# A change to a kernel

A Trainium2 kernel in raw Bass. Each change is traced through the code before it is run; then its result is given, and at the end why.

## The inputs

From the reference program:

~~~python
kernel_name = 'mk_gnn_resnorm_d4_gnn_r16_01fff4'
~~~

The reference program's inputs, by name, type and shape:

~~~text
x: float32 [6250, 128]
src: int32 [100000]
dst: int32 [100000]
edge_attr_3: float32 [100000, 3]
edge_weight: float32 [100000]
L0_gnn_W_att_w: float32 [128, 128]
L0_gnn_W_att_b: float32 [128]
L0_gnn_W1_w: float32 [128, 128]
L0_gnn_W1_b: float32 [128]
L0_gnn_W2_w: float32 [128, 128]
L0_gnn_W2_b: float32 [128]
L0_gnn_a: float32 [256, 1]
L1_gnn_Wq: float32 [128, 128]
L1_gnn_Wk: float32 [128, 128]
L1_gnn_Wv: float32 [128, 128]
L1_gnn_We: float32 [3, 4]
L1_gnn_Wo: float32 [128, 128]
L1_gnn_bo: float32 [128]
L1_gnn_Wm: float32 [256, 128]
L1_gnn_bm: float32 [128]
L2_gnn_We1: float32 [256, 64]
L2_gnn_be1: float32 [64]
L2_gnn_We2: float32 [64, 64]
L2_gnn_be2: float32 [64]
L2_gnn_Wn1: float32 [192, 128]
L2_gnn_bn1: float32 [128]
L2_gnn_Wn2: float32 [128, 128]
L2_gnn_bn2: float32 [128]
L3_gnn_W1: float32 [128, 128]
L3_gnn_b1: float32 [128]
L3_gnn_W2: float32 [128, 128]
L3_gnn_b2: float32 [128]
~~~

## The kernel

This version passes the check below. Parts that the changes do not touch are left out, as marked.

~~~python
import concourse.bass as bass
from concourse import mybir
from contextlib import ExitStack
F32 = mybir.dt.float32
BF16 = mybir.dt.bfloat16
I32 = mybir.dt.int32
U32 = mybir.dt.uint32
ALU = mybir.AluOpType
ACT = mybir.ActivationFunctionType
AX = mybir.AxisListType
P = 128
D = 128
N, E = 6250, 100000
ET = -(-E // P)
BT = 4
NT = -(-N // (P * BT)) * BT
NB = NT // BT
NP = NT * P
G = 4
RING = 4
USED = -(-N // P)
STEPS = -(-(ET + USED - 1) // (G * RING)) * G * RING
GROUPS = STEPS // G
ITERS = GROUPS // RING
SB = -(-STEPS // P)
COLS = SB * P
CG = 8
CRING = 12
CSLOTS = CG * CRING
# ... lines 30 to 33 left out
AW = 132
H, HD = 4, 32
EH = 64
PAD_DST = 1 << 20
SORT = 8 * P
SORT_TILES = SORT
KEY_TOP = 1 << 30
KEY_BITS = 13
KEY_PAD = 511.75
SCALE = float(HD) ** -0.5
# ... lines 44 to 46 left out
    def __init__(self, eng, sem, base=0):
        self.eng, self.sem, self.base, self.n = eng, sem, base, 0
# ... lines 49 to 51 left out
    def wait(self):
        self.eng.wait_ge(self.sem, self.base + self.n)
# ... lines 54 to 63 left out
def build(nc, x, edge_i, edge_f, W_att_w, W_att_b, W1_w, W1_b, W2_w, W2_b, a_vec,
# ... lines 65 to 67 left out
    with ctx:
        def sb(name, shape, dt=F32):
            return ctx.enter_context(nc.sbuf_tensor(name, shape, dt))
        early, early_sems = ExitStack(), []
        def sem(name, early_only=True):
            if early_only and early_sems is not None:
                early_sems.append(early.enter_context(nc.semaphore(name)))
                return early_sems[-1]
# ... lines 76 to 82 stand in the diff
        t4 = dram("table_gcn2", [NP, D])
        sorted_dram = dram("sorted_dram", [SORT_TILES, P])
        step2_slot_dram = nc.dram_tensor("step2_slot_dram", [COLS], I32, kind="Internal").ap()
        step2_node_dram = nc.dram_tensor("step2_node_dram", [COLS], I32, kind="Internal").ap()
# ... lines 87 to 94 left out
        ring = arena[:, NT * 3 * D // 2:NT * 3 * D // 2 + RING * G * 2 * D].rearrange("p (s d) -> p s d", s=RING * G)
        conv_ring = arena[:, 0:CSLOTS * D]
        ROW2 = 3 * EH // 2
        at = [CSLOTS * ROW2]
        mlp_ring = arena[:, 0:at[0]].bitcast(BF16)
        def arena_rows(words, rows=P):
# ... lines 101 to 106 left out
        dst_score = look[:, 0:NT, :].rearrange("p t c -> p (t c)").bitcast(F32)[:, 0:NP]
        dis = sb("dis", [P, NT])
        neg_max = sb("neg_max", [P, NT + G - 1])
# ... lines 110 to 116 stand in the diff
        ew_now = sb("ew_now", [P, RING * CG])
        bias_now = sb("bias_now", [P, RING, G * H])
        hot = sb("hot", [P, RING, G, P], BF16)
        hotf = sb("hotf", [P, RING, G, P])
        hotT = sb("hotT", [P, RING, G * P], BF16)
        wide = sb("wide", [P, RING, G, AW])
        lg = sb("lg", [P, RING, 2, G * H])
        small = sb("small", [P, RING, 8 * G])
        junk = sb("junk", [P, 2, G * D])
        put_i = sb("put_i", [P, RING, G], I32)
        iota_i = sb("iota_i", [P, P], I32)
        iota = sb("iota", [P, P])
        iota_b = sb("iota_b", [P, P], BF16)
        ident = sb("ident", [P, P])
        ident_b = sb("ident_b", [P, P], BF16)
# ... lines 132 to 137 stand in the diff
        eps = sb("eps", [P, 1])
# ... lines 139 to 164 left out
        ringf = ring[:, :, :].rearrange("p a b -> p (a b)")
        tA, tB, tC, tX, tN, tY = (ringf[:, n * BT * D:(n + 1) * BT * D].rearrange("p (t d) -> p t d", t=BT) for n in range(6))
        tT0 = ringf[:, 6 * BT * D:6 * BT * D + BT * AW].rearrange("p (t c) -> p t c", t=BT)
# ... lines 168 to 174 left out
        last_i = key[0:1, 0:ET].bitcast(I32)
        tabf = tab[:, :, :].rearrange("p t c -> p (t c)")
# ... lines 177 to 191 left out
        rel2 = tabf[:, keep:keep + COLS]
        dst2_t = tabf[:, keep + COLS:keep + 2 * COLS].bitcast(I32)
        pair = [ctx.enter_context(nc.psum_tensor(f"pair{n}", [P, 1024], F32)) for n in range(4)]
# ... lines 195 to 202 stand in the diff
        zeros2 = wide[0:1, :, :, :].rearrange("p a b c -> p (a b c)")[:, P + 2 * CG * EH:2 * P + 3 * CG * EH].bitcast(BF16)[:, 0:512]
        hot8 = hotf[:, :, :, :].rearrange("p a b c -> p (a b c)").rearrange("p (k u e) -> p k u e", k=2, u=CG)
        step_slot = hot[:, :, :, :].rearrange("p a b c -> p (a b c)").bitcast(I32)[0:1, 0:STEPS]
        step_offset = hotT[:, :, :].rearrange("p a b -> p (a b)").bitcast(I32)[0:1, 0:STEPS]
        zeros = wide[0:1, 0, :, :].rearrange("p u c -> p (u c)").bitcast(BF16)[:, 0:512]
        slot_i = sb("slot_i", [P, SB], I32)
        rounds = sem("gather_rounds", False)
        gathered = [sem(f"gathered{g}", False) for g in range(RING)]
        conv_gathered = [sem(f"conv_gathered{g}", False) for g in range(CRING)]
        conv_count = [0] * CRING
        slots_out = sem("slots_out", False)
        gcount = [0]
        v, s_, t_, q_ = nc.vector, nc.scalar, nc.tensor, nc.gpsimd
        loaded_dst, loaded_w, loaded_x = sem("loaded_dst"), sem("loaded_w"), sem("loaded_x")
        iota_made, const_made = sem("iota_made"), sem("const_made")
        prep_v = sem("prep_vector")
        node_out, steps_got, keys_done, tiles_done = sem("node_out"), sem("steps_got"), sem("keys_done"), sem("tiles_done")
# ... lines 220 to 225 stand in the diff
        with nc.Block() as block:
            @block.sync
            def _(sp):
                with nc.allow_non_contiguous_dma(reason="last dst of each tile, columns of biases"):
                    sp.dma_start(last_i[:, :], edge_i[:, 2 * P - 1:2 * P].rearrange("t one -> one t")).then_inc(loaded_dst, 16)
# ... lines 231 to 264 left out
                    sp.wait_ge(rows_cleared, 1)
                    for b in range(SB):
                        n = min(P, ET - b * P)
                        sp.dma_start(tile_rows[0:n, b, :, :].rearrange("p e r -> p (e r)"), edge_i[b * P:b * P + n, :]).then_inc(loaded_tiles, 16)
                    sp.wait_ge(tiles_done, 1)
                    sp.dma_start(step_node_dram.rearrange("(b p) -> p b", p=P), part_i[:, :]).then_inc(node_out, 16)
                    sp.wait_ge(node_out, 16)
                    sp.dma_start(step_node[:, :], step_node_dram.rearrange("(one s) -> one s", one=1)).then_inc(node_in, 16)
                    sp.wait_ge(slots_done, 1)
                    sp.dma_start(step_slot_dram.rearrange("(b p) -> p b", p=P), slot_i[:, :]).then_inc(slots_out, 16)
                sp.wait_ge(loaded_x, 16)
                sp.wait_ge(loaded_w, NW[0])
                sp.wait_ge(node_in, 16)
                sp.wait_ge(slots_out, 16)
            @block.gpsimd
            def _(pool):
                q_.iota(iota_i[:, :], pattern=[[1, P]], base=0, channel_multiplier=0).then_inc(iota_made, 1)
# ... lines 282 to 288 stand in the diff
                for b in range(SB):
                    at = bass.IndirectOffsetOnAxis(ap=put_i[:, :, :].rearrange("p a b -> p (a b)")[:, b:b + 1].bitcast(U32), axis=0)
                    q_.indirect_dma_start(got_i[:, b, :], None, edge_i, at).then_inc(steps_got, 16)
                    q_.indirect_dma_start(got_f[:, b, :], None, edge_f, at).then_inc(steps_got, 16)
# ... lines 293 to 295 left out
            def _(dve):
# ... lines 297 to 336 left out
                v.tensor_copy(slot_i[:, :], slot).then_inc(slots_done, 1)
                dve.wait_ge(loaded_tiles, 16 * SB)
                v.tensor_copy(tile_rows_f.rearrange("p (b r) -> p b r", b=SB), tile_rows[:, :, 0, :]).then_inc(tiles_ready, 1)
# ... lines 340 to 342 left out
                v.tensor_copy(part_i[:, :], small[:, 0, 0:SB]).then_inc(tiles_done, 1)
                ch(v.tensor_scalar(out=small[:, 3, 0:SB], in0=small[:, 2, 0:SB], scalar1=float(P), scalar2=None, op0=ALU.mult))
# ... lines 345 to 350 stand in the diff
                for b in range(SB):
                    last = v.tensor_scalar(out=got_if[:, b, P:2 * P], in0=got_if[:, b, P:2 * P],
                                           scalar1=small[:, 3, b:b + 1], scalar2=None, op0=ALU.subtract)
                last.then_inc(rows_ready, 1)
                for b in range(SB):
                    at = slice(b * P, (b + 1) * P)
# ... lines 357 to 413 left out
        def tiles(b):
            return bass.ds(b * BT, BT)
# ... lines 416 to 419 left out
        def place(k, g, placed, *columns):
            for now, every in columns + ((idx_now, src_i),):
                last = s_.copy(now[:, g * G:(g + 1) * G], every[:, bass.ds(k * G, G)])
            last.then_inc(placed, 1)
# ... lines 424 to 456 left out
        def normalize(ch, b, y, outs, std):
# ... lines 458 to 460 left out
            for u in range(BT):
                last = v.tensor_scalar(out=outs[u], in0=y[:, u, :], scalar1=mv[:, u, 0:1], scalar2=stat[:, u, 6:7],
                                       op0=ALU.subtract, op1=ALU.mult)
            return last
# ... lines 465 to 670 stand in the diff
        assert SHARE * NB <= COLS
        with nc.Block() as block:
            @block.gpsimd
            def _(pool):
                pool.sem_inc(x_T, 1)
                with pool.Fori(0, NB) as b:
                    pool.wait_ge(x_T, b + 1)
                    pool.sem_inc(rounds, 1)
                    q_.tensor_copy(tX[:, :, :], xs[:, tiles(b), :]).then_inc(x_staged, 1)
# ... lines 680 to 694 left out
            def _(act):
                with act.Fori(0, NB) as b:
                    act.wait_ge(x_T, b + 2)
                    s_.copy(rT[:, 0, :], bank[0][:, :]).then_inc(xT_kept, 1)
                    act.wait_ge(score_mm, b + 1)
                    s_.activation(dst_score[:, bass.ds(b * BT * P, BT * P)], bank[3][:, :], ACT.Identity, bias=wad[:, 1:2])
# ... lines 701 to 725 left out
            def _(sp):
# ... lines 727 to 776 stand in the diff
                    nodes = nodes_of(dve, regs, g)
                    dve.wait_ge(l0_placed, k + 1)
# ... lines 779 to 796 left out
                def back(i, g):
                    k = i * RING + g
                    nodes = nodes_of(dve, regs, g)
                    def add(u):
                        here = flat(acc[:, bass.ds(nodes[u], 1), 0:D + 2])
                        if u:
                            dve.wait_ge(l0_acc[u - 1], k + 1)
                        else:
                            dve.wait_ge(l0_sum, k + 1)
                            dve.wait_ge(l0_acc[G - 1], k + 2)
# ... lines 807 to 823 stand in the diff
             "hn", "c", "mixed", "prod", "prodT", "prodT_kept", "mm", "xn", "xnT", "xnT_kept", "kv_mm", "q_mm", "kv_kept", "q0",
# ... lines 825 to 991 left out
            def _(pool):
                with pool.Fori(0, ITERS) as i:
                    for g in range(RING):
                        gather(pool, i * RING + g, g, t1, 2 * D, l1_placed, t1_out)
# ... lines 996 to 1050 left out
                def turn(i, g):
                    pe.wait_ge(l1_hot, i * RING + g + 1)
                    for u in range(G):
                        last = t_.transpose(TR[:, :].bitcast(BF16)[:, u * P:(u + 1) * P], hot[:, g, u, :], ident_b[:, :])
                    last.then_inc(l1_hotT, 1)
# ... lines 1056 to 1164 left out
            def _(sp):
                for used in early_sems[0::4]:
                    sp.sem_clear(used)
            @block.scalar
            def _(act):
                for used in early_sems[1::4]:
                    act.sem_clear(used)
            @block.vector
            def _(dve):
                for used in early_sems[2::4]:
                    dve.sem_clear(used)
            @block.tensor
            def _(pe):
                for used in early_sems[3::4]:
                    pe.sem_clear(used)
# ... lines 1180 to 1421 left out
                def turn(k, g):
                    pe.wait_ge(l2_hot, k + 1)
                    at_least(pe, l2_hot_kept, k, 0)
                    for u in range(CG):
                        last = t_.transpose(TR.bitcast(BF16)[:, u * P:(u + 1) * P], hot_b8[:, g % 2, u, :], ident_b[:, :])
                    last.then_inc(l2_hotT, 1)
# ... lines 1428 to 1676 left out
                    def step(i, g, k):
                        act.wait_ge(summed, k + 1)
                        if not isinstance(k, int) or k + LAG + 1 < CTILE_GROUPS:
                            place_tiles(k + LAG + 1, (g + LAG + 1) % CRING)
                        place_steps(k + RING, g + RING).then_inc(placed, 1)
# ... lines 1682 to 1770 left out
            def _(act):
                with act.Fori(0, NB) as b:
                    act.wait_ge(n4_rT, b + 1)
                    s_.activation(rT[:, 0, :], bank[0][:, :], ACT.Relu, bias=bg1c[:, 0:1]).then_inc(n4_rT_kept, 1)
            @block.gpsimd
            def _(pool):
                pool.wait_ge(n4_own, NB)
                q_.memset(acc_all[:, :, :], 0.0)
            @block.sync
            def _(sp):
                sp.sem_inc(n4_kept, 1)
                with sp.Fori(0, NB) as b:
                    sp.wait_ge(n4_kept, b + 2)
                    sp.dma_start(t4.rearrange("(t p) c -> p t c", p=P)[:, tiles(b), :], tab[:, tiles(b), 0:D]).then_inc(t4_out, 16)
                sp.wait_ge(t4_out, 16 * NB)
# ... lines 1786 to 1811 left out
            def _(act):
                with act.Fori(0, NB) as b:
                    root(act, b, n5_var, n5_std)
# ... lines 1815 to 1827 left out
            def _(sp):
                with sp.Fori(0, NB) as b:
                    sp.wait_ge(n5_done, b + 1)
                    sp.dma_start(out.rearrange("(t p) c -> p t c", p=P)[:, tiles(b), :], tab[:, tiles(b), 0:D]).then_inc(n5_out, 16)
                sp.wait_ge(n5_out, 16 * NB)
# ... lines 1833 to 1857 left out
~~~

## The check

Each version is built for the chip and then run in the instruction-level simulator with its race detector on. The run must end, and the outputs must be finite and agree with the reference within bounds. A version can fail by a data race, a semaphore race, a deadlock, NaN or inf, wrong values, a read of memory that it has not written, or a refusal by the build. The simulator fills memory that was never written with NaN and refuses most reads of bytes that still belong to an earlier tile. The race detector takes semaphore waits and drains, with what follows from them, as order. Queue order serves between TensorE's matmuls and transposes, except in the row-tile case below; on another engine it does not order a compute instruction's write after an earlier compute instruction's read, whatever the distance. It also counts as data races, when nothing orders them, two engines on one PSUM bank and 32-partition quadrant, reads included; two matmuls from different row tiles of one tiling mode into one bank and quadrant; and two Pool instructions in which different Q7 cores both read or both write the same 16 partitions, the cores being counted from each operand's start partition. A wait on an engine's compute instruction covers its earlier compute instructions. Most reads of SBUF or PSUM bytes last written under another tensor's name are refused, padding included.

## Change 1, to the kernel above

~~~diff
--- before.py
+++ after.py
@@ -76,7 +76,7 @@
             return ctx.enter_context(nc.semaphore(name))
         def dram(name, shape):
             return nc.dram_tensor(name, shape, F32, kind="Internal").ap()
-        t0 = dram("table_attention", [NP, AW])
+        t0 = dram("table_attention", [NP, 2 * D])
         t1 = dram("table_key_value", [NP, 2 * D])
         t2 = nc.dram_tensor("table_edge_mlp", [NP, 3 * EH], BF16, kind="Internal").ap()
         t3 = dram("table_gcn1", [NP, D])
@@ -110,7 +110,7 @@
         src_i = sb("src_i", [P, COLS], I32)
         rel = sb("rel", [P, COLS])
         ew = sb("ew", [P, COLS])
-        key = sb("key", [P, COLS])
+        key = sb("key", [P, SORT])
         step_node = sb("step_node", [1, COLS], I32)
         idx_now = sb("idx_now", [P, CSLOTS], I32)
         rel_now = sb("rel_now", [P, CSLOTS])
@@ -132,6 +132,8 @@
         part_i = sb("part_i", [P, SB], I32)
         part = sb("part", [P, SB])
         sign = sb("sign", [P, 2])
+        part1 = sb("part1", [P, SB])
+        tiny = sb("tiny", [P, 4, SB])
         sign_i = sb("sign_i", [P, 1], I32)
         pick_last = sb("pick_last", [P, P])
         ones = sb("ones", [P, P])
@@ -195,8 +197,9 @@
         bank = [pair[n // 2][:, (n % 2) * 512:(n % 2 + 1) * 512] for n in range(8)]
         tile_rows = ringf[:, 0:2 * COLS].bitcast(I32).rearrange("p (b e r) -> p b e r", b=SB, e=2)
         tile_rows_f = ringf[:, 2 * COLS:3 * COLS]
-        sort_a = ringf[:, 2 * COLS:2 * COLS + SORT]
-        sort_b = ringf[:, 2 * COLS + SORT:2 * COLS + 2 * SORT]
+        pad_key = tile_rows_f.rearrange("p (b r) -> p b r", b=SB)
+        sort_a = hot[:, :, :, :].rearrange("p a b c -> p (a b c)").bitcast(F32)
+        sort_b = hotT[:, :, :].rearrange("p a b -> p (a b)").bitcast(F32)
         hot_b8 = hot[:, :, :, :].rearrange("p a b c -> p (a b c)").rearrange("p (k u e) -> p k u e", k=2, u=CG)
         hotT8 = hotT[:, :, :].rearrange("p a b -> p (a b)").rearrange("p (k e) -> p k e", k=2)
         s2 = wide[:, :, :, :].rearrange("p a b c -> p (a b c)")[:, P:P + 2 * CG * EH].rearrange("p (k e) -> p k e", k=2)
@@ -220,6 +223,7 @@
         rows_ready, rows_T, rows_kept = sem("rows_ready"), sem("rows_T"), sem("rows_kept")
         w_T, scratch_used, node_in = sem("w_T"), sem("scratch_used"), sem("node_in")
         tile_row_done, keys_T = sem("tile_row_done"), sem("keys_T")
+        sort_v, pick_made = sem("sort_vector"), sem("pick_made")
         rows_cleared, loaded_tiles, slots_done, tiles_ready, tiles_T = (
             sem("rows_cleared"), sem("loaded_tiles"), sem("slots_done"), sem("tiles_ready"), sem("tiles_T"))
         NW = [0]
@@ -282,7 +286,10 @@
                 q_.iota(part_i[:, :], pattern=[[P, SB]], base=0, channel_multiplier=1).then_inc(iota_made, 1)
                 q_.iota(src_i[0:1, 0:ET], pattern=[[1, ET]], base=0, channel_multiplier=0).then_inc(iota_made, 1)
                 q_.memset(ident[:, :], 0.0).then_inc(iota_made, 1)
-                pool.wait_ge(iota_made, 4)
+                q_.memset(pick_last[:, :], 0.0).then_inc(iota_made, 1)
+                pool.wait_ge(iota_made, 5)
+                q_.affine_select(out=pick_last[:, :], in_=pick_last[:, :], compare_op=ALU.not_equal, fill=1.0,
+                                 base=1 - P, pattern=[[0, P]], channel_multiplier=1).then_inc(pick_made, 1)
                 q_.affine_select(out=ident[:, :], in_=ident[:, :], compare_op=ALU.not_equal, fill=1.0,
                                  base=0, pattern=[[-1, P]], channel_multiplier=1).then_inc(const_made, 1)
                 pool.wait_ge(keys_done, 1)
@@ -345,6 +352,25 @@
                 dve.wait_ge(tiles_T, 1)
                 ch(v.tensor_copy(src_t[:, 0:512], bank[6][:, :]))
                 ch(v.tensor_copy(src_t[:, 512:COLS], bank[7][:, 0:COLS - 512]))
+                keys_i = key[:, 0:COLS].bitcast(I32).rearrange("p (b r) -> p b r", b=SB)
+                ch(v.tensor_scalar(out=keys_i, in0=tile_rows[:, :, 0, :], scalar1=KEY_BITS, scalar2=KEY_TOP,
+                                   op0=ALU.logical_shift_left, op1=ALU.bitwise_or))
+                ch(v.tensor_scalar(out=pad_key, in0=tile_rows[:, :, 1, :], scalar1=float(1 << KEY_BITS), scalar2=KEY_PAD, op0=ALU.is_ge, op1=ALU.mult))
+                ch(v.tensor_copy(sign_i[:, :], part[:, 0:1]))
+                ch(v.memset(key[:, COLS:SORT], KEY_PAD))
+                ch(v.tensor_scalar(out=part1[:, :], in0=part[:, :], scalar1=1.0, scalar2=None, op0=ALU.add))
+                ch.wait()
+                ch(v.tensor_tensor(out=keys_i, in0=keys_i, in1=tile_rows[:, :, 1, :], op=ALU.bitwise_or))
+                ch(v.tensor_scalar(out=sign_i[:, :], in0=sign_i[:, :], scalar1=1, scalar2=None, op0=ALU.bitwise_and))
+                ch.wait()
+                ch(v.tensor_tensor(out=key[:, 0:COLS], in0=key[:, 0:COLS], in1=tile_rows_f, op=ALU.max))
+                ch(v.tensor_copy(sign[:, 1:2], sign_i[:, :]))
+                ch.wait()
+                odd = key[:, :].rearrange("p (m h) -> p m h", h=2)[:, :, 1]
+                ch(v.tensor_scalar(out=odd, in0=odd, scalar1=-1.0, scalar2=None, op0=ALU.mult))
+                ch(v.tensor_scalar(out=sign[:, 0:1], in0=sign[:, 1:2], scalar1=-2.0, scalar2=1.0, op0=ALU.mult, op1=ALU.add))
+                ch.wait()
+                ch(v.tensor_scalar(out=sign[:, 1:2], in0=sign[:, 0:1], scalar1=-1.0, scalar2=None, op0=ALU.mult))
                 dve.wait_ge(steps_got, 32 * SB)
                 ch(v.tensor_copy(got_if, got_i))
                 ch.wait()
@@ -465,206 +491,6 @@
         def root(act, b, var, std):
             act.wait_ge(var, b + 1)
             s_.activation(stat[:, :, 6], mv[:, :, 1], ACT.Sqrt, bias=eps[:, 0:1]).then_inc(std, 1)
-        (sort_v, sort_rows, sort_T, sort_kept, sort_written, sort_last, sort_lastB, sort_steps, sort_got, sort_rel, sort_relT, sort_slots, sort_nodes,
-         sort_out, sort_iota, sort_pick) = (sem(f"sort_{n}") for n in (
-             "vector", "rows", "T", "kept", "written", "last", "last_spread", "steps", "got", "rel", "rel_T", "slots", "nodes", "out", "iota", "pick"))
-        TURNS = 15
-        with nc.Block() as block:
-            tile_iota_i = tabf[:, 0:SORT].bitcast(I32)
-            tile_iota = tabf[:, SORT:2 * SORT]
-            last_tile_i = tabf[:, 2 * SORT:3 * SORT].bitcast(I32)
-            last_tile = ringf[:, 0:SORT]
-            picked = ringf[:, SORT:SORT + COLS].bitcast(I32)
-            turned = []
-            @block.vector
-            def _(dve):
-                ch = Chain(dve, sort_v)
-                now, then = sort_a, sort_b
-                def ordered(a, b, lo, hi, swapped=None):
-                    for out, op in ((lo, ALU.min), (hi, ALU.max)):
-                        if swapped is None:
-                            ch(v.tensor_tensor(out=out, in0=a, in1=b, op=op))
-                        else:
-                            neg, plain = (b, a) if swapped else (a, b)
-                            ch(v.scalar_tensor_tensor(out=out, in0=neg, scalar=-1.0, in1=plain, op0=ALU.mult, op1=op))
-                def merge(source, out, d):
-                    x, y = (t.rearrange("p (m h d) -> p m h d", h=2, d=d) for t in (source, out))
-                    ordered(x[:, :, 0, :], x[:, :, 1, :], y[:, :, 0, :], y[:, :, 1, :])
-                def first_merge(source, out, k, limit):
-                    if 2 * k <= limit:
-                        x, y = (t.rearrange("p (m s h d) -> p m s h d", s=2, h=2, d=k // 2) for t in (source, out))
-                        for s in range(2):
-                            ordered(x[:, :, s, 0, :], x[:, :, s, 1, :], y[:, :, s, 0, :], y[:, :, s, 1, :], swapped=(s == 0))
-                    else:
-                        x, y = (t.rearrange("p (m h d) -> p m h d", h=2, d=k // 2) for t in (source, out))
-                        ordered(x[:, :, 0, :], x[:, :, 1, :], y[:, :, 0, :], y[:, :, 1, :], swapped=True)
-                keys_i = now[:, 0:COLS].bitcast(I32).rearrange("p (b r) -> p b r", b=SB)
-                pads = then[:, 0:COLS].rearrange("p (b r) -> p b r", b=SB)
-                ch(v.tensor_scalar(out=keys_i, in0=tile_rows[:, :, 0, :], scalar1=KEY_BITS, scalar2=KEY_TOP,
-                                   op0=ALU.logical_shift_left, op1=ALU.bitwise_or))
-                ch(v.tensor_scalar(out=pads, in0=tile_rows[:, :, 1, :], scalar1=float(1 << KEY_BITS), scalar2=KEY_PAD, op0=ALU.is_ge, op1=ALU.mult))
-                ch(v.tensor_copy(sign_i[:, :], part[:, 0:1]))
-                ch(v.memset(now[:, COLS:SORT], KEY_PAD))
-                ch.wait()
-                ch(v.tensor_tensor(out=keys_i, in0=keys_i, in1=tile_rows[:, :, 1, :], op=ALU.bitwise_or))
-                ch(v.tensor_scalar(out=sign_i[:, :], in0=sign_i[:, :], scalar1=1, scalar2=None, op0=ALU.bitwise_and))
-                ch.wait()
-                ch(v.tensor_tensor(out=now[:, 0:COLS], in0=now[:, 0:COLS], in1=then[:, 0:COLS], op=ALU.max))
-                ch(v.tensor_copy(sign[:, 1:2], sign_i[:, :]))
-                ch.wait()
-                odd = now.rearrange("p (m h) -> p m h", h=2)[:, :, 1]
-                ch(v.tensor_scalar(out=odd, in0=odd, scalar1=-1.0, scalar2=None, op0=ALU.mult))
-                ch(v.tensor_scalar(out=sign[:, 0:1], in0=sign[:, 1:2], scalar1=-2.0, scalar2=1.0, op0=ALU.mult, op1=ALU.add))
-                ch.wait()
-                ch(v.tensor_scalar(out=sign[:, 1:2], in0=sign[:, 0:1], scalar1=-1.0, scalar2=None, op0=ALU.mult))
-                k = 2
-                while k < SORT:
-                    ch.wait()
-                    first_merge(now, then, k, SORT)
-                    now, then = then, now
-                    d = k // 4
-                    while d:
-                        ch.wait()
-                        merge(now, then, d)
-                        now, then = then, now
-                        d //= 2
-                    k *= 2
-                half = SORT // 2
-                ch.wait()
-                ch(v.tensor_scalar(out=ringf[:, 0:half], in0=now[:, half:SORT], scalar1=sign[:, 1:2], scalar2=None, op0=ALU.mult))
-                ch.wait()
-                for out, op in ((then[:, 0:half], ALU.min), (then[:, half:SORT], ALU.max)):
-                    ch(v.scalar_tensor_tensor(out=out, in0=now[:, 0:half], scalar=sign[:, 0:1], in1=ringf[:, 0:half], op0=ALU.mult, op1=op))
-                now, then = then, now
-                d = half // 2
-                def merges(d):
-                    nonlocal now, then
-                    while d:
-                        ch.wait()
-                        merge(now, then, d)
-                        now, then = then, now
-                        d //= 2
-                def turn():
-                    nonlocal now, then
-                    ch.wait()
-                    turned.append((now, then))
-                    dve.sem_inc(sort_rows, 1)
-                    now, then = then, now
-                    dve.wait_ge(sort_kept, 2 * len(turned))
-                merges(d)
-                k = 2
-                while k <= P:
-                    turn()
-                    first_merge(now, then, k, P)
-                    now, then = then, now
-                    merges(k // 4)
-                    turn()
-                    merge(now, then, half)
-                    now, then = then, now
-                    merges(half // 2)
-                    k *= 2
-                turn()
-                assert len(turned) == TURNS
-                source = now
-                ch(v.tensor_scalar(out=dst2_t.rearrange("q (p b) -> q b p", b=SORT // P),
-                                   in0=source.bitcast(I32).rearrange("q (b p) -> q b p", p=P)[:, :, 0:COLS * P // SORT],
-                                   scalar1=(1 << KEY_BITS) - 1, scalar2=None, op0=ALU.bitwise_and))
-                ch(v.tensor_scalar(out=last_tile_i, in0=source.bitcast(I32), scalar1=KEY_BITS + 7, scalar2=63,
-                                   op0=ALU.logical_shift_right, op1=ALU.bitwise_and))
-                ch.wait()
-                v.tensor_copy(last_tile, last_tile_i).then_inc(sort_last, 1)
-                dve.wait_ge(sort_iota, 1)
-                ch(v.tensor_copy(tile_iota, tile_iota_i))
-                ch.wait()
-                dve.wait_ge(sort_lastB, 1)
-                keys2 = last_tile_i.bitcast(F32)
-                dve.wait_ge(sort_last, 1)
-                ch(v.tensor_add(keys2, tile_iota, pair[1][:, :]))
-                ch.wait()
-                ch(v.memset(tile_iota, 1.0))
-                ch.wait()
-                for b in range(SB):
-                    ch.wait()
-                    ch(v.scalar_tensor_tensor(out=tabf[:, 0:SORT], in0=keys2, scalar=part[:, b:b + 1], in1=tile_iota,
-                                              op0=ALU.is_lt, op1=ALU.mult, accum_out=small[:, 0, b:b + 1]))
-                ch.wait()
-                e, node = small[:, 1, 0:SB], small[:, 2, 0:SB]
-                ch(v.tensor_scalar(out=e, in0=small[:, 0, 0:SB], scalar1=float(ET - 1), scalar2=None, op0=ALU.min))
-                ch.wait()
-                v.tensor_copy(put_i[:, :, :].rearrange("p a b -> p (a b)")[:, 0:SB], e).then_inc(sort_steps, 1)
-                ch(v.tensor_sub(node, part[:, :], e))
-                ch.wait()
-                ch(v.tensor_scalar(out=small[:, 3, 0:SB], in0=node, scalar1=float(P), scalar2=None, op0=ALU.mult))
-                ch(v.tensor_scalar(out=node, in0=node, scalar1=float(NT - 1), scalar2=None, op0=ALU.min))
-                ch.wait()
-                v.tensor_copy(part_i[:, :], node).then_inc(sort_nodes, 1)
-                for m in (8 * CSLOTS, 4 * CSLOTS, 2 * CSLOTS, CSLOTS):
-                    ch(v.tensor_scalar(out=small[:, 3, SB:2 * SB], in0=e, scalar1=float(m), scalar2=float(-m), op0=ALU.is_ge, op1=ALU.mult))
-                    ch.wait()
-                    ch(v.tensor_add(e, e, small[:, 3, SB:2 * SB]))
-                    ch.wait()
-                v.tensor_copy(slot_i[:, :], e).then_inc(sort_slots, 1)
-                dve.wait_ge(sort_got, 16 * SB)
-                ch(v.tensor_scalar(out=picked, in0=picked, scalar1=KEY_BITS, scalar2=(1 << KEY_BITS) - 1,
-                                   op0=ALU.logical_shift_right, op1=ALU.bitwise_and))
-                ch.wait()
-                src2 = tabf[:, 0:COLS]
-                ch(v.tensor_copy(src2, picked))
-                ch.wait()
-                for b in range(SB):
-                    at = slice(b * P, (b + 1) * P)
-                    last = v.tensor_scalar(out=src2[:, at], in0=src2[:, at], scalar1=small[:, 3, b:b + 1], scalar2=None, op0=ALU.subtract)
-                last.then_inc(sort_rel, 1)
-                dve.wait_ge(sort_relT, 1)
-                v.tensor_copy(rel2[:, 0:512], bank[0])
-                ch(v.tensor_copy(rel2[:, 512:COLS], bank[1][:, 0:COLS - 512]))
-                ch.wait()
-            @block.tensor
-            def _(pe):
-                for n, (rows, _) in enumerate(turned):
-                    pe.wait_ge(sort_rows, n + 1)
-                    for b in range(SORT // P):
-                        last = t_.transpose(pair[0][:, b * P:(b + 1) * P], rows[:, b * P:(b + 1) * P], ident[:, :])
-                        if b % 4 == 3:
-                            last.then_inc(sort_T, 1)
-                pe.wait_ge(sort_pick, 1)
-                pe.wait_ge(sort_last, 1)
-                for h in range(2):
-                    last = t_.matmul(bank[2 + h][:, :], pick_last[:, :], last_tile[:, h * 512:(h + 1) * 512], start=True, stop=True)
-                last.then_inc(sort_lastB, 1)
-                pe.wait_ge(sort_rel, 1)
-                for b in range(SB):
-                    last = t_.transpose(bank[b // 4][:, b % 4 * P:(b % 4 + 1) * P], tabf[:, b * P:(b + 1) * P], ident[:, :])
-                last.then_inc(sort_relT, 1)
-            @block.scalar
-            def _(act):
-                for n, (_, columns) in enumerate(turned):
-                    for h in range(2):
-                        act.wait_ge(sort_T, 2 * n + h + 1)
-                        s_.copy(columns[:, h * 512:(h + 1) * 512], bank[h]).then_inc(sort_kept, 1)
-            @block.gpsimd
-            def _(pool):
-                q_.iota(tile_iota_i, pattern=[[1, SORT // P], [SORT // P, P]], base=0, channel_multiplier=0).then_inc(sort_iota, 1)
-                q_.memset(pick_last[:, :], 0.0).then_inc(sort_out, 1)
-                pool.wait_ge(sort_out, 1)
-                q_.affine_select(out=pick_last[:, :], in_=pick_last[:, :], compare_op=ALU.not_equal, fill=1.0,
-                                 base=1 - P, pattern=[[0, P]], channel_multiplier=1).then_inc(sort_pick, 1)
-                pool.wait_ge(sort_steps, 1)
-                pool.wait_ge(sort_written, 16)
-                for b in range(SB):
-                    at = bass.IndirectOffsetOnAxis(ap=put_i[:, :, :].rearrange("p a b -> p (a b)")[:, b:b + 1].bitcast(U32), axis=0)
-                    q_.indirect_dma_start(picked.bitcast(F32)[:, b * P:(b + 1) * P], None, sorted_dram, at).then_inc(sort_got, 16)
-            @block.sync
-            def _(sp):
-                final = turned[-1][0]
-                sp.wait_ge(sort_rows, TURNS)
-                sp.dma_start(sorted_dram.rearrange("(p t) e -> p (t e)", p=P), final).then_inc(sort_written, 16)
-                with nc.allow_non_contiguous_dma(reason="step tables"):
-                    sp.wait_ge(sort_nodes, 1)
-                    sp.dma_start(step2_node_dram.rearrange("(b p) -> p b", p=P), part_i[:, :]).then_inc(sort_out, 16)
-                    sp.wait_ge(sort_slots, 1)
-                    sp.dma_start(step2_slot_dram.rearrange("(b p) -> p b", p=P), slot_i[:, :]).then_inc(sort_out, 16)
-                sp.wait_ge(sort_out, 33)
         x_staged, x_T, xT_kept, t0_mm, t0_kept, score_mm, t0_out, t0_free, n0_v = (
             sem(f"n0_{n}") for n in ("x_staged", "x_T", "xT_kept", "t0_mm", "t0_kept", "score_mm", "t0_out", "t0_free", "vector"))
         SHARE = -(-STEPS // NB)
@@ -727,50 +553,182 @@
                 sp.sem_inc(t0_free, 1)
                 with sp.Fori(0, NB) as b:
                     sp.wait_ge(t0_kept, b + 2)
-                    sp.dma_start(t0.rearrange("(t p) c -> p t c", p=P)[:, tiles(b), :], tT0[:, :, :]).then_inc(t0_out, 16)
+                    sp.dma_start(t0.rearrange("(t p) c -> p t c", p=P)[:, tiles(b), 0:AW], tT0[:, :, :]).then_inc(t0_out, 16)
                     sp.wait_ge(t0_out, 16 * b + 16)
                     sp.sem_inc(t0_free, 1)
         l0_placed, l0_logit, l0_wide, l0_sum, l0_v, l0_p = (
             sem(f"l0_{n}") for n in ("placed", "logit", "wide", "sum", "vector", "prob"))
         l0_acc = [sem(f"l0_acc{u}") for u in range(G)]
+        (sort_rows, sort_T, sort_kept, sort_written, sort_last, sort_lastB, sort_steps, sort_got, sort_rel, sort_relT, sort_slots, sort_nodes,
+         sort_out) = (sem(f"sort_{n}") for n in (
+             "rows", "T", "kept", "written", "last", "last_spread", "steps", "got", "rel", "rel_T", "slots", "nodes", "out"))
+        turned, late = [], {}
+        def unrolled(step):
+            for k in range(GROUPS):
+                step(k // RING, k % RING, min(k, RING), min(GROUPS - 1 - k, RING))
         with nc.Block() as block:
-            @block.gpsimd
-            def _(pool):
-                with pool.Fori(0, ITERS) as i:
-                    for g in range(RING):
-                        gather(pool, i * RING + g, g, t0, AW, l0_placed, t0_out)
-            @block.scalar
-            def _(act):
-                for k in range(RING):
-                    place(k, k, l0_placed, (rel_now, rel), (ew_now, ew))
-                with act.Fori(0, ITERS) as i:
-                    for g in range(RING):
-                        k = i * RING + g
-                        act.wait_ge(l0_logit, k + 1)
-                        s_.activation(small[:, g, 0:G], lg[:, g, 1, 0:G], ACT.Exp).then_inc(l0_p, 1)
-                        s_.copy(wide[:, g, :, D + 1], ew_now[:, g * G:(g + 1) * G])
-                        act.wait_ge(l0_p, k + 1)
-                        for u in range(G):
-                            last = s_.activation(wide[:, g, u, 0:D + 1], ring[:, g * G + u, 0:D + 1], ACT.Identity,
-                                                 scale=small[:, g, u:u + 1])
-                        last.then_inc(l0_wide, 1)
-                        act.wait_ge(l0_wide, k + 1)
-                        place(k + RING, g, l0_placed, (rel_now, rel), (ew_now, ew))
-            @block.tensor
-            def _(pe):
-                with pe.Fori(0, ITERS) as i:
-                    for g in range(RING):
-                        k = i * RING + g
-                        pe.wait_ge(l0_wide, k + 1)
-                        pe.wait_ge(l0_acc[G - 1], k + 1)
-                        for u in range(G):
-                            last = t_.matmul(bank[2 * (g % 2) + u // 2][:, (u % 2) * AW:(u % 2) * AW + D + 2],
-                                             hotf[:, g, u, :], wide[:, g, u, 0:D + 2], start=True, stop=True)
-                        last.then_inc(l0_sum, 1)
             @block.vector
             def _(dve):
                 regs = node_regs(dve, "l0_node", RING)
-                def step(i, g, past):
+                now_at = [0]
+                def sorting():
+                    ch = Chain(dve, sort_v)
+                    now, then, other = key[:, :], sort_a, sort_b
+                    def ordered(a, b, lo, hi, negated=None):
+                        for out, op in ((lo, ALU.min), (hi, ALU.max)):
+                            if negated is None:
+                                ch(v.tensor_tensor(out=out, in0=a, in1=b, op=op))
+                            else:
+                                neg, plain = (b, a) if negated else (a, b)
+                                ch(v.scalar_tensor_tensor(out=out, in0=neg, scalar=-1.0, in1=plain, op0=ALU.mult, op1=op))
+                    def merge(source, out, d):
+                        x, y = (t.rearrange("p (m h d) -> p m h d", h=2, d=d) for t in (source, out))
+                        ordered(x[:, :, 0, :], x[:, :, 1, :], y[:, :, 0, :], y[:, :, 1, :])
+                    def first_merge(source, out, k, limit):
+                        if 2 * k <= limit:
+                            x, y = (t.rearrange("p (m s h d) -> p m s h d", s=2, h=2, d=k // 2) for t in (source, out))
+                            for s in range(2):
+                                ordered(x[:, :, s, 0, :], x[:, :, s, 1, :], y[:, :, s, 0, :], y[:, :, s, 1, :], negated=(s == 0))
+                        else:
+                            x, y = (t.rearrange("p (m h d) -> p m h d", h=2, d=k // 2) for t in (source, out))
+                            ordered(x[:, :, 0, :], x[:, :, 1, :], y[:, :, 0, :], y[:, :, 1, :], negated=True)
+                    def turn():
+                        ch.wait()
+                        turned.append((now_at[0], now, then))
+                        dve.sem_inc(sort_rows, 1)
+                    half = SORT // 2
+                    k = 2
+                    while k < SORT:
+                        ch.wait()
+                        first_merge(now, then, k, SORT)
+                        now, then, other = then, (other if k == 2 else now), None
+                        yield
+                        d = k // 4
+                        while d:
+                            ch.wait()
+                            merge(now, then, d)
+                            now, then = then, now
+                            yield
+                            d //= 2
+                        k *= 2
+                    ch.wait()
+                    ch(v.tensor_scalar(out=key[:, 0:half], in0=now[:, half:SORT], scalar1=sign[:, 1:2], scalar2=None, op0=ALU.mult))
+                    ch.wait()
+                    for out, op in ((then[:, 0:half], ALU.min), (then[:, half:SORT], ALU.max)):
+                        ch(v.scalar_tensor_tensor(out=out, in0=now[:, 0:half], scalar=sign[:, 0:1], in1=key[:, 0:half], op0=ALU.mult, op1=op))
+                    now, then = then, now
+                    yield
+                    d = half // 2
+                    while d:
+                        ch.wait()
+                        merge(now, then, d)
+                        now, then = then, now
+                        if d > 1:
+                            yield
+                        d //= 2
+                    k = 2
+                    while k <= P:
+                        turn()
+                        now, then = then, now
+                        yield
+                        yield
+                        dve.wait_ge(sort_kept, 2 * len(turned))
+                        first_merge(now, then, k, P)
+                        now, then = then, now
+                        d = k // 4
+                        while d:
+                            yield
+                            ch.wait()
+                            merge(now, then, d)
+                            now, then = then, now
+                            d //= 2
+                        turn()
+                        now, then = then, now
+                        yield
+                        yield
+                        dve.wait_ge(sort_kept, 2 * len(turned))
+                        merge(now, then, half)
+                        now, then = then, now
+                        d = half // 2
+                        while d:
+                            yield
+                            ch.wait()
+                            merge(now, then, d)
+                            now, then = then, now
+                            d //= 2
+                        k *= 2
+                    turn()
+                    now, then = then, now
+                    yield
+                    yield
+                    dve.wait_ge(sort_kept, 2 * len(turned))
+                    columns = now.bitcast(I32)
+                    last_i = key[:, :].bitcast(I32)
+                    ch(v.tensor_scalar(out=dst2_t.rearrange("q (p b) -> q b p", b=SORT // P),
+                                       in0=columns.rearrange("q (b p) -> q b p", p=P)[:, :, 0:COLS * P // SORT],
+                                       scalar1=(1 << KEY_BITS) - 1, scalar2=None, op0=ALU.bitwise_and))
+                    yield
+                    ch(v.tensor_scalar(out=last_i, in0=columns, scalar1=KEY_BITS + 7, scalar2=63,
+                                       op0=ALU.logical_shift_right, op1=ALU.bitwise_and))
+                    yield
+                    by_block = dict(b=SORT // P)
+                    ch.wait()
+                    dve.wait_ge(sort_written, 16)
+                    v.tensor_tensor(out=then.rearrange("q (b p) -> q b p", **by_block), in0=last_i.rearrange("q (b p) -> q b p", **by_block),
+                                    in1=iota[:, 1:1 + SORT // P].unsqueeze(2).to_broadcast([P, SORT // P, P]), op=ALU.add).then_inc(sort_last, 1)
+                    late["last"] = (now_at[0], then)
+                    yield
+                    yield
+                    dve.wait_ge(sort_lastB, 1)
+                    ch(v.scalar_tensor_tensor(out=key[:, :].rearrange("q (b p) -> q b p", **by_block),
+                                              in0=iota[:, :].unsqueeze(1).to_broadcast([P, SORT // P, P]), scalar=float(SORT // P),
+                                              in1=pair[3][:, :].rearrange("q (b p) -> q b p", **by_block), op0=ALU.mult, op1=ALU.add))
+                    counts, e, node, base = (tiny[:, n, :] for n in range(4))
+                    for b in range(SB):
+                        yield
+                        ch.wait()
+                        ch(v.scalar_tensor_tensor(out=now, in0=key[:, :], scalar=part1[:, b:b + 1], in1=key[:, :],
+                                                  op0=ALU.is_lt, op1=ALU.min, accum_out=counts[:, b:b + 1]))
+                    yield
+                    ch.wait()
+                    ch(v.tensor_scalar(out=e, in0=counts, scalar1=float(ET - 1), scalar2=None, op0=ALU.min))
+                    ch.wait()
+                    v.tensor_copy(put_i[:, :, :].rearrange("p a b -> p (a b)")[:, 0:SB], e).then_inc(sort_steps, 1)
+                    ch(v.tensor_sub(node, part[:, :], e))
+                    yield
+                    ch.wait()
+                    ch(v.tensor_scalar(out=base, in0=node, scalar1=float(P), scalar2=None, op0=ALU.mult))
+                    ch(v.tensor_scalar(out=node, in0=node, scalar1=float(NT - 1), scalar2=None, op0=ALU.min))
+                    ch.wait()
+                    v.tensor_copy(part_i[:, :], node).then_inc(sort_nodes, 1)
+                    for m in (8 * CSLOTS, 4 * CSLOTS, 2 * CSLOTS, CSLOTS):
+                        yield
+                        ch(v.tensor_scalar(out=counts, in0=e, scalar1=float(m), scalar2=float(-m), op0=ALU.is_ge, op1=ALU.mult))
+                        ch.wait()
+                        ch(v.tensor_add(e, e, counts))
+                        ch.wait()
+                    v.tensor_copy(slot_i[:, :], e).then_inc(sort_slots, 1)
+                    late["steps"] = now_at[0]
+                    yield
+                    picked = key[:, 0:COLS].bitcast(I32)
+                    dve.wait_ge(sort_got, 16 * SB)
+                    ch(v.tensor_scalar(out=picked, in0=picked, scalar1=KEY_BITS, scalar2=(1 << KEY_BITS) - 1,
+                                       op0=ALU.logical_shift_right, op1=ALU.bitwise_and))
+                    ch.wait()
+                    src2 = then[:, 0:COLS]
+                    ch(v.tensor_copy(src2, picked))
+                    ch.wait()
+                    for b in range(SB):
+                        at = slice(b * P, (b + 1) * P)
+                        last = v.tensor_scalar(out=src2[:, at], in0=src2[:, at], scalar1=base[:, b:b + 1], scalar2=None, op0=ALU.subtract)
+                    last.then_inc(sort_rel, 1)
+                    late["rel"] = src2
+                    dve.wait_ge(sort_relT, 1)
+                    v.tensor_copy(rel2[:, 0:512], bank[4])
+                    ch(v.tensor_copy(rel2[:, 512:COLS], bank[5][:, 0:COLS - 512]))
+                    ch.wait()
+                sort = sorting()
+                def step(i, g, past, left):
                     k = i * RING + g
                     ch = Chain(dve, l0_v, 2 * k)
                     add = back(*later(i, g, -2)) if past >= 2 else lambda u: None
@@ -807,17 +765,99 @@
                         v.tensor_add(here, here, bank[2 * (g % 2) + u // 2][:, (u % 2) * AW:(u % 2) * AW + D + 2]).then_inc(l0_acc[u], 1)
                     return add
                 def step_and_load(i, g, past, left):
-                    step(i, g, past)
+                    step(i, g, past, left)
                     if left:
                         j, h = later(i, g, 1)
                         load_nodes(dve, regs, j * RING + h, h)
+                    if past >= 2:
+                        now_at[0] = i * RING + g
+                        next(sort, None)
                 dve.sem_inc(l0_acc[G - 1], 2)
                 load_nodes(dve, regs, 0, 0)
-                edge_rounds(dve, step_and_load)
+                unrolled(step_and_load)
                 for g in range(RING - 2, RING):
                     add = back(ITERS - 1, g)
                     for u in range(G):
                         add(u)
+                for _ in sort:
+                    pass
+            @block.gpsimd
+            def _(pool):
+                with pool.Fori(0, ITERS) as i:
+                    for g in range(RING):
+                        gather(pool, i * RING + g, g, t0[:, 0:D + 2], D + 2, l0_placed, t0_out)
+                pool.wait_ge(sort_steps, 1)
+                pool.wait_ge(sort_written, 16)
+                for b in range(SB):
+                    at = bass.IndirectOffsetOnAxis(ap=put_i[:, :, :].rearrange("p a b -> p (a b)")[:, b:b + 1].bitcast(U32), axis=0)
+                    q_.indirect_dma_start(key[:, b * P:(b + 1) * P], None, sorted_dram, at).then_inc(sort_got, 16)
+            @block.sync
+            def _(sp):
+                sp.wait_ge(sort_rows, len(turned))
+                sp.dma_start(sorted_dram.rearrange("(p t) e -> p (t e)", p=P), turned[-1][1]).then_inc(sort_written, 16)
+                with nc.allow_non_contiguous_dma(reason="step tables"):
+                    sp.wait_ge(sort_nodes, 1)
+                    sp.dma_start(step2_node_dram.rearrange("(b p) -> p b", p=P), part_i[:, :]).then_inc(sort_out, 16)
+                    sp.wait_ge(sort_slots, 1)
+                    sp.dma_start(step2_slot_dram.rearrange("(b p) -> p b", p=P), slot_i[:, :]).then_inc(sort_out, 16)
+                sp.wait_ge(sort_out, 32)
+            @block.scalar
+            def _(act):
+                turns = {at: (n, columns) for n, (at, _, columns) in enumerate(turned)}
+                def keep_turned(n, columns):
+                    for h in range(2):
+                        act.wait_ge(sort_T, 2 * n + h + 1)
+                        s_.copy(columns[:, h * 512:(h + 1) * 512], bank[4 + h]).then_inc(sort_kept, 1)
+                def step(i, g, past, left):
+                    k = i * RING + g
+                    act.wait_ge(l0_logit, k + 1)
+                    s_.activation(small[:, g, 0:G], lg[:, g, 1, 0:G], ACT.Exp).then_inc(l0_p, 1)
+                    s_.copy(wide[:, g, :, D + 1], ew_now[:, g * G:(g + 1) * G])
+                    act.wait_ge(l0_p, k + 1)
+                    for u in range(G):
+                        last = s_.activation(wide[:, g, u, 0:D + 1], ring[:, g * G + u, 0:D + 1], ACT.Identity,
+                                             scale=small[:, g, u:u + 1])
+                    last.then_inc(l0_wide, 1)
+                    act.wait_ge(l0_wide, k + 1)
+                    if k + RING < GROUPS:
+                        place(k + RING, g, l0_placed, (rel_now, rel), (ew_now, ew))
+                    if k in turns:
+                        keep_turned(*turns[k])
+                for k in range(RING):
+                    place(k, k, l0_placed, (rel_now, rel), (ew_now, ew))
+                unrolled(step)
+            @block.tensor
+            def _(pe):
+                turns = {at: (n, rows) for n, (at, rows, _) in enumerate(turned)}
+                def turn(n, rows):
+                    pe.wait_ge(sort_rows, n + 1)
+                    for b in range(SORT // P):
+                        last = t_.transpose(pair[2][:, b * P:(b + 1) * P], rows[:, b * P:(b + 1) * P], ident[:, :])
+                        if b % 4 == 3:
+                            last.then_inc(sort_T, 1)
+                def spread_last(last_tile):
+                    pe.wait_ge(pick_made, 1)
+                    pe.wait_ge(sort_last, 1)
+                    for h in range(2):
+                        last = t_.matmul(bank[6 + h], pick_last[:, :], last_tile[:, h * 512:(h + 1) * 512], start=True, stop=True)
+                    last.then_inc(sort_lastB, 1)
+                def step(i, g, past, left):
+                    k = i * RING + g
+                    pe.wait_ge(l0_wide, k + 1)
+                    pe.wait_ge(l0_acc[G - 1], k + 1)
+                    for u in range(G):
+                        last = t_.matmul(bank[2 * (g % 2) + u // 2][:, (u % 2) * AW:(u % 2) * AW + D + 2],
+                                         hotf[:, g, u, :], wide[:, g, u, 0:D + 2], start=True, stop=True)
+                    last.then_inc(l0_sum, 1)
+                    if k in turns:
+                        turn(*turns[k])
+                    if k == late["last"][0]:
+                        spread_last(late["last"][1])
+                unrolled(step)
+                pe.wait_ge(sort_rel, 1)
+                for b in range(SB):
+                    last = t_.transpose(bank[4 + b // 4][:, b % 4 * P:(b % 4 + 1) * P], late["rel"][:, b * P:(b + 1) * P], ident[:, :])
+                last.then_inc(sort_relT, 1)
         gcount[0] += ITERS
         (n1_hn, n1_c, n1_mixed, n1_prod, n1_prodT, n1_prodT_kept, n1_mm, n1_xn, n1_xnT, n1_xnT_kept, n1_kv_mm, n1_q_mm, n1_kv_kept, n1_q0,
          n1_cx, n1_q_rest, n1_q1, n1_split, t1_out, t1_free, n1_copied, n1_v, n1_deg, n1_dis, n1_var, n1_std) = (sem(f"n1_{n}") for n in (
~~~

### Trace

1. The diff, hunk by hunk.
   - `t0` rows widen from AW = 132 to 2 * D = 256 floats.
   - `key` grows from COLS to SORT columns.
   - `part1` and `tiny` are new.
   - `sort_a` and `sort_b` move from `ringf` to `hot` and `hotT`; `pad_key` views `tile_rows_f`.
   - `sort_v` and `pick_made` are created earlier.
   - Pool builds `pick_last` in the first block, with `iota_made` awaited at 5.
   - DVE builds the sort keys and `sign` in the first block.
   - The standalone sort block is removed.
   - The `t0` store writes columns 0:AW.
   - The layer 0 block is unrolled on DVE, ACT and PE. The sort becomes a generator advanced once per DVE step. PE, ACT, SP and Pool get the turns (banks 4 and 5), the spread (banks 6 and 7), the DMAs, and the final `sort_got` and `sort_rel` work.

2. Constants. ET = 782, USED = 49, STEPS = ceil(830/16) * 16 = 832, GROUPS = 208, ITERS = 52, SB = 7, COLS = 896, NT = 52. `hot` holds 4 * 4 * 128 = 2048 bf16, which is 1024 fp32 and equals SORT; `hotT` holds the same. The views fit. SBUF grows by 512 bytes for `key`, 28 for `part1` and 112 for `tiny`, which is small.

3. `pick_last`: does the fifth increment spoil the wait? The increments are `iota_i`, `part_i`, `src_i`, `ident` and `pick_last`, which makes 5, and Pool waits for 5 before both selects. PE waits `pick_made` before its use. This closes.

4. Keys: `keys_i` and `pad_key` come from `tile_rows`, which is covered by the wait on `loaded_tiles`. `pad_key` overwrites `tile_rows_f` after `tiles_T`, so PE has finished with it. `ch.wait()` separates each dependent pair. `key` is fully written: 0:896 by the keys and 896:1024 by the memset.

5. Buffers in the generator. At k = 2, `key` goes to `sort_a`; then `now` = `sort_a` and `then` = `sort_b`. At k = 4, `sort_a` goes to `sort_b`, and `then` becomes `sort_a`. Later steps swap the two. `key[:, 0:half]` serves as scratch only after waits. Whether hidden layer 0 lines touch `hot` is not printed; the printed matmul reads `hotf`.

6. Turns. DVE does `ch.wait()` and increments `sort_rows`. PE waits n + 1, writes banks 4 and 5 and increments `sort_T` after blocks 3 and 7. ACT waits 2n + 1 and 2n + 2 and copies each bank. DVE waits `sort_kept` at 2 per turn before touching either buffer. The Trainium skill's page on PSUM makes simultaneous access to one bank and quadrant by two engines an error; here PE returns to bank 4 only after the next `sort_rows`, which follows `sort_kept`. Layer 0 uses banks 0 to 3. Could a turn block its own group? PE's turn at step k needs only the DVE's post at the end of step k, and DVE waits two steps later. No cycle arises there.

7. Counting keys. The spread gives last + b + 1 and the next operation adds 8 * p. The old value was last + b + 8 * p compared with `part`; the new one is compared with `part1` = part + 1. Values are at least 1, so `min` of the 0/1 comparison with the key is the same indicator that `mult` by 1.0 gave. The old accumulation summed under op1 = mult, so it is not a reduction by op1. The count agrees.

8. Where do the generator's segments fall? `next(sort, None)` runs when `past >= 2`, that is for k = 2..207, giving 206 calls. Yields:
   - `while k < SORT`: log2(k) yields for each k = 2..512, so 1 + ... + 9 = 45.
   - Half step: 1. Merges d = 256..1 yield only for d > 1: 8. Running total 54.
   - For k = 2..128: two turns with 2 yields each, log2(k) - 1 in the first merges, and 9 for d = 256..1. That is 12 + log2(k); over seven values 84 + 28 = 112. Total 166.
   - Final turn 2, `dst2_t` 1, `last_i` 1, spread 2: total 172.
   - Counting loop 7, then the yield after it 1, then after `node` 1: total 181.
   - Four `m` values 4, and the yield after `late["steps"]` 1: total 186.

   Segment 187 starts at `dve.wait_ge(sort_got, 16 * SB)`. Segment j runs at step k = j + 1, so this is at k = 188, inside the unrolled loop. The tail `for _ in sort: pass` finds nothing left.

9. Can `sort_got` reach 112 while DVE is held at the end of step 188? Pool issues the `sorted_dram` gathers after `with pool.Fori(0, ITERS)`, which covers groups 0..207, and `gather` is handed `l0_placed`; its body is left out. ACT places k + 4 in its step k, after `act.wait_ge(l0_logit, k + 1)` and `act.wait_ge(l0_wide, k + 1)`. With DVE stopped after step 188, ACT can place at most about group 192, so a gather that waits for its placement cannot reach 207. Pool would then never leave the loop.

10. A second check does not need the body of `gather`. Supposing `sort_got` were met, the same segment goes on to `dve.wait_ge(sort_relT, 1)` with no yield between. PE increments `sort_relT` only after `unrolled(step)` has passed all 208 steps. PE step k has `pe.wait_ge(l0_acc[G - 1], k + 1)`. The count starts at 2 from `dve.sem_inc(l0_acc[G - 1], 2)`, and the printed add increments it once per group, for group k - 2 inside DVE step k. After DVE step 188, groups 0..186 are added, so the value is 2 + 187 = 189. PE step 188 needs 189 and passes; step 189 needs 190, which only DVE step 189 supplies. DVE waits for PE's tail and PE waits for DVE's next step. The cycle is closed on every schedule.

11. Remaining places. SP's waits on `sort_rows` at 15, `sort_nodes` and `sort_slots` are met by step 187. `then` is overwritten only after `sort_written`. `t0[:, 0:D + 2]` starts at column 0 and its rows are stored at 0:AW, so the bytes read were written. The final `bank[4]` and `bank[5]` reads would be ordered by `sort_relT`, were it reached.

12. Weighing. No ordering fault appears in the earlier segments. The hang at DVE step 188 is certain from the count of 186 yields against 206 calls, and it does not need the body of `gather`. The forecast is that the run stops with DVE, PE, ACT and Pool waiting on each other.

Verdict before the run: it deadlocks (chance of passing: 4 in 100).

### Result

The version was refused by the build.

~~~text
AssertionError: indirect_dma_start: the indexed AP [[256, 6656], [1, 130]] (in_ when in_offset is given, out when out_offset is given) must be contiguous. The chip reads each indexed row at base + index * (product of the sizes after the offset axis) and ignores the AP's strides. Index a contiguous view instead, for example flatten the tensor and multiply the indices by the real row stride.
  line 1895, in kernel: build(nc, *args, out)
  line 784, in build: @block.gpsimd
  line 788, in _: gather(pool, i * RING + g, g, t0[:, 0:D + 2], D + 2, l0_placed, t0_out)
  line 456, in gather: q_.indirect_dma_start(ring[:, slot, 0:width], None, table, bass.IndirectOffsetOnAxis(
~~~

## Trying a fix

The build refuses `gather(pool, i * RING + g, g, t0[:, 0:D + 2], D + 2, l0_placed, t0_out)`. `[[256, 6656], [1, 130]]` is 6656 = NP rows stepping 2 * D = 256 and a width of D + 2 = 130. An indexed gather would step 130 and ignore 256, so every row after row 0 would be wrong. Change 1 widened `t0` and sliced it. The table must be contiguous and fully written. Gathering all 256 columns would read 132 to 255, which the store `0:AW` leaves out; AW = 132 for table and gather meets both demands. Other printed indexed tables are whole. Step 10's cycle would follow: segment 187 waits for `sort_relT` at k = 188, before PE can finish. That segment must run after DVE's unrolled steps.

~~~diff
--- before.py
+++ after.py
@@ -77,5 +77,5 @@
         def dram(name, shape):
             return nc.dram_tensor(name, shape, F32, kind="Internal").ap()
-        t0 = dram("table_attention", [NP, 2 * D])
+        t0 = dram("table_attention", [NP, AW])
         t1 = dram("table_key_value", [NP, 2 * D])
         t2 = nc.dram_tensor("table_edge_mlp", [NP, 3 * EH], BF16, kind="Internal").ap()
@@ -770,5 +770,5 @@
                         j, h = later(i, g, 1)
                         load_nodes(dve, regs, j * RING + h, h)
-                    if past >= 2:
+                    if past >= 2 and "steps" not in late:
                         now_at[0] = i * RING + g
                         next(sort, None)
@@ -786,5 +786,5 @@
                 with pool.Fori(0, ITERS) as i:
                     for g in range(RING):
-                        gather(pool, i * RING + g, g, t0[:, 0:D + 2], D + 2, l0_placed, t0_out)
+                        gather(pool, i * RING + g, g, t0, AW, l0_placed, t0_out)
                 pool.wait_ge(sort_steps, 1)
                 pool.wait_ge(sort_written, 16)
~~~

Table, store and gather all have 132 columns again, as in the passing version. `late["steps"]` is set in segment 186, at k = 187, so later steps leave the generator suspended. The tail resumes it after the last adds, when Pool can leave its loop and PE can reach `sort_rel`. Banks 4 and 5 are free by then. The remaining risk is an overlap of the sort's buffers with layer 0 lines left out, or a left-out reader of `key`. Chance of passing: 77 in 100.

The patched version stopped with an error in the simulator.

~~~text
RuntimeError: Attempt to update semaphore #169 n5_done but it's being used by a software dma
~~~

### A second try, on top of the first

The first fault is gone: the build passes and the simulator runs. The new message names #169 `n5_done`, an engine's counter in the last phase, as used by a software DMA. No printed DMA increments `n5_done`. `sem` gives early semaphores to `early` and clears them through `early_sems`; their numbers are then likely handed out again. Two printed early ones count Pool's indirect DMAs: `steps_got`, 32 * SB = 224, and `sort_got`, 16 * SB = 112. Change 1 dropped four sort names, added `pick_made`, moved `sort_v` and reordered creation, so numbers shift and `n5_done` likely inherits one of these two. Clearing leaves the DMA's claim. The gathers' semaphores already pass `False` and are kept; both counters need the same, since the message does not say which owned 169.

~~~diff
--- before.py
+++ after.py
@@ -220,5 +220,5 @@
         iota_made, const_made = sem("iota_made"), sem("const_made")
         prep_v = sem("prep_vector")
-        node_out, steps_got, keys_done, tiles_done = sem("node_out"), sem("steps_got"), sem("keys_done"), sem("tiles_done")
+        node_out, steps_got, keys_done, tiles_done = sem("node_out"), sem("steps_got", False), sem("keys_done"), sem("tiles_done")
         rows_ready, rows_T, rows_kept = sem("rows_ready"), sem("rows_T"), sem("rows_kept")
         w_T, scratch_used, node_in = sem("w_T"), sem("scratch_used"), sem("node_in")
@@ -561,5 +561,5 @@
         l0_acc = [sem(f"l0_acc{u}") for u in range(G)]
         (sort_rows, sort_T, sort_kept, sort_written, sort_last, sort_lastB, sort_steps, sort_got, sort_rel, sort_relT, sort_slots, sort_nodes,
-         sort_out) = (sem(f"sort_{n}") for n in (
+         sort_out) = (sem(f"sort_{n}", n != "got") for n in (
              "rows", "T", "kept", "written", "last", "last_spread", "steps", "got", "rel", "rel_T", "slots", "nodes", "out"))
         turned, late = [], {}
~~~

Both counters now hold their numbers to the end of the kernel, so no later engine counter can receive one. Each is waited on for one total only, so neither needs clearing. The early phase holds as many semaphores as before; the later phase holds two more, which could pass the limit. A left-out early semaphore of a Pool DMA, or a value fault in the last phase, could still show. Chance of passing: 84 in 100.

The patched version passed the check.

The passing run confirms the three changes together; it was in the simulator, not on a chip. They cure the two reported faults; the guard `"steps" not in late` is there against a hang that no run showed. Given up are the 256-float rows of `t0` and the 130-wide gather. Which counter held number 169, how numbers are reused, and that clearing leaves the DMA's claim are guesses that no printed line settles. It is not shown that both counters need it. "dropped four sort names" is false: three left the tuple, `vector` only moved to `sort_v`, and `pick_made` stands in for `pick`.

## Why change 1 failed

The first rule comes from the refusal itself: an indexed row is found by the product of the sizes after the offset axis, and the strides of the view are ignored. Before the change, `t0` had exactly AW columns and was passed whole with width AW, so view and row were equal.

The simulator's error gives a second rule: an engine may not update a semaphore that a software DMA is using. As the second try reads it, the claim outlasts `sem_clear`, so a semaphore that a Pool DMA counted on may not, with no more than a `sem_clear` between, later serve an engine. The message alone does not say this, and nothing printed shows that a chip would go wrong here. The line `gathered = [sem(f"gathered{g}", False) for g in range(RING)]` already keeps the ring gathers' semaphores from being handed out again, while `steps_got` and `sort_got` were early ones. The run after both passed `False` bears this out but does not show which of them clashed. What protected the kernel before the change was likely the order in which semaphores were created, which the change altered. That rests on left-out lines.

On a chip. The build refuses this version, so no program exists and nothing reaches a chip.

The trace in hindsight. Step 11 went wrong. It took `t0[:, 0:D + 2]` and asked only whether its bytes were written. It assumed that a column slice is a legal indexed operand. Its claim that the bytes read were written is false too: rows stepping 130 through rows stored every 256 floats would also reach columns past AW. Step 1 noted that `t0` widens and that its store writes 0:AW, but did not list the changed gather argument. The other printed ring gather, on `t1, 2 * D`, passes a whole table.

Steps 8 and 10 recount correctly. That hang was never run: the build stopped first, and both later runs already had the guard `"steps" not in late`. With it the generator stays parked until the last adds are done, when the count is 210 and PE can finish its 208 steps. Step 12 and the verdict were false in forecasting that the run stops in this hang: a refusal while building comes before any semaphore wait. Step 9 leans on the unprinted body of `gather`.

Step 1 recorded that `sort_v` and `pick_made` are created earlier, but no step asked what a new order of creation does to the semaphores that Pool's DMAs count on.

To carry over. When a change widens a DRAM table that an indirect DMA indexes, or slices its columns for the gather, compare the row stride with the product of the sizes after the offset axis. An operand check that can refuse the build ranks ahead of any hang found by tracing waits. When a change adds, drops or reorders semaphores, check that none used by a software DMA can later serve an engine with no more than a `sem_clear` between.
